# A change to a kernel

A Trainium2 kernel in raw Bass. Each change is traced through the code before it is run; then its result is given, and at the end why.

## The inputs

From the reference program:

~~~python
kernel_name = 'mk_gnn_preln_d2_gnn_r8_2edf58'
~~~

The reference program's inputs, by name, type and shape:

~~~text
x: float32 [12500, 32]
src: int32 [400000]
dst: int32 [400000]
edge_attr_3: float32 [400000, 3]
edge_weight: float32 [400000]
L0_gnn_Wq: float32 [32, 32]
L0_gnn_Wk: float32 [32, 32]
L0_gnn_Wv: float32 [32, 32]
L0_gnn_Wo: float32 [32, 32]
L1_gnn_w1: float32 [1, 64]
L1_gnn_b1: float32 [64]
L1_gnn_w2: float32 [64, 384]
L1_gnn_b2: float32 [384]
~~~

## The kernel

This version passes the check below. Parts that the changes do not touch are left out, as marked.

~~~python
from contextlib import ExitStack
from math import pi, sqrt
import concourse.bass as bass
from concourse import mybir
FP32 = mybir.dt.float32
BF16 = mybir.dt.bfloat16
I32 = mybir.dt.int32
U32 = mybir.dt.uint32
ALU = mybir.AluOpType
ACT = mybir.ActivationFunctionType
AX = mybir.AxisListType
P = 128
NODES, EDGES, D = 12500, 400000, 32
HEADS, DH = 4, 8
BLOCKS = 98
NODES_PAD = P * BLOCKS
GROUP = 4
BLOCKS_UP = 100
BATCH = 5
TURNS = BLOCKS_UP // (GROUP * BATCH)
T = 54
SLOTS = 3132
CHUNKS = SLOTS // T
PAIRS = CHUNKS // 2
EDGES_PAD = P * SLOTS
TRI = 3
SIX = 2 * TRI
HALF = T // 2
GPC = T // TRI
SPC = T // SIX
ROWW = 128
SP_, SC_ = 116, 27
BB = BLOCKS + 1
PARTS = 3
STATE = 40
HC = DH + 1
SUMS = HEADS * HC
HID = 64
VU = 8
JC = 16
COLS = 32
FOLD = 7
BIG = 1.0e30
FAR = float(1 << 22)
# ... lines 45 to 48 left out
N1 = sqrt(4.0 * pi) * sqrt(3.0) / sqrt(32.0)
assert CHUNKS * T == SLOTS and 2 * PAIRS == CHUNKS and GPC * TRI == T and SP_ * SC_ * ROWW == EDGES_PAD
def spread(ap, n):
    return ap.rearrange("p (a o) -> p a o", o=1).to_broadcast([ap.shape[0], ap.shape[1], n])
def spread_front(ap, n):
    return ap.rearrange("p (o a) -> p o a", o=1).to_broadcast([ap.shape[0], n, ap.shape[1]])
def chain(engine, done, base=0):
    count = [0]
    def settle():
        engine.wait_ge(done, base + count[0])
    def step(instruction, hold=True):
        count[0] += 1
        instruction.then_inc(done, 1)
        if hold:
            settle()
    step.count, step.settle = count, settle
    return step
def pairs(engine, body):
    with engine.Fori(0, PAIRS - 1) as i:
        body(i, False)
    body(PAIRS - 1, True)
def pairs_apart(engine, body):
    body(0, True, False)
    with engine.Fori(1, PAIRS - 1) as i:
        body(i, False, False)
    body(PAIRS - 1, False, True)
def build_identity(pool, step, ident):
    step(pool.memset(ident[:, :], 0.0))
    step(pool.affine_select(out=ident[:, :], in_=ident[:, :], compare_op=ALU.not_equal, fill=1.0,
                            base=0, pattern=[[-1, P]], channel_multiplier=1))
def normalise(nc, vec, step, squares, x, h, mean, var, root_asked, root_done, asked):
    step(nc.vector.tensor_reduce(mean[:, :], x, axis=AX.X, op=ALU.add))
    step(nc.vector.tensor_scalar(mean[:, :], mean[:, :], 1.0 / D, None, ALU.mult))
    step(nc.vector.tensor_tensor(h, x, spread(mean[:, :], D), ALU.subtract))
    step(nc.vector.tensor_tensor(squares, h, h, ALU.mult))
    step(nc.vector.tensor_reduce(var[:, :], squares, axis=AX.X, op=ALU.add))
    step(nc.vector.tensor_scalar(var[:, :], var[:, :], 1.0 / D, 1e-5, ALU.mult, ALU.add))
    vec.sem_inc(root_asked, 1)
    vec.wait_ge(root_done, asked)
    step(nc.vector.reciprocal(var[:, :], var[:, :]))
    step(nc.vector.scalar_tensor_tensor(out=h, in0=h, scalar=0.0, in1=spread(var[:, :], D),
                                        op0=ALU.max, op1=ALU.mult))
def prologue(nc, a, k):
    with ExitStack() as ctx:
        sb = lambda name, shape, dt=FP32: ctx.enter_context(nc.sbuf_tensor(name, shape, dt))
        pb = lambda name, shape, dt=FP32: ctx.enter_context(nc.psum_tensor(name, shape, dt))
        sem = lambda name: ctx.enter_context(nc.semaphore(name))
# ... lines 96 to 142 left out
        with nc.Block() as block:
# ... lines 144 to 216 left out
            def _(pe):
                pe.wait_ge(onehots, 1)
                for s in range(SC_):
                    nc.tensor.matmul(psC[:, 0:BB], above[:, s, 0:P], ones[:, :], start=(s == 0), stop=False)
                    last = nc.tensor.matmul(psC[:, 0:BB], here[:, s, :], less[:, s, :], start=False, stop=(s == SC_ - 1))
                last.then_inc(counted, 1)
                pe.wait_ge(w_loaded, 16 * GROUP * 3)
                pe.wait_ge(pool_done, 3)
                with pe.Fori(0, TURNS) as i:
                    pe.wait_ge(staged, i + 1)
                    for g in range(BATCH):
                        last = nc.tensor.transpose(psT[:, (g * P) // 512, (g * P) % 512:(g * P) % 512 + P],
                                                   stage[:, g, :], ident[:, :])
                    last.then_inc(turned, 1)
                    pe.wait_ge(hT_ready, i + 1)
                    for g in range(BATCH):
                        last = nc.tensor.matmul(psM[:, g, 0:GROUP * 3 * D], hT[:, g, :],
                                                wqkv[:, :, :].rearrange("p j c -> p (j c)"), start=True, stop=True)
                    last.then_inc(projected, 1)
            @block.vector
            def _(vec):
# ... lines 238 to 305 left out
def attention(nc, a, k):
    with ExitStack() as ctx:
        sb = lambda name, shape, dt=FP32: ctx.enter_context(nc.sbuf_tensor(name, shape, dt))
        sem = lambda name: ctx.enter_context(nc.semaphore(name))
# ... lines 310 to 341 left out
        with nc.Block() as block:
            @block.sync
            def _(sp):
                base = a["dst_ext"]
                before = base[0:EDGES_PAD].rearrange("(p s) -> p s", s=SLOTS)
                def load_src(b, at):
                    sp.dma_start(src_i[b][:, :], edges("src")[:, bass.ds(at, T)]).then_inc(src_loaded[b], 16)
                load_src(0, 0)
                load_src(1, T)
                def body(i, last):
                    for b in range(2):
                        at = i * (2 * T) + b * T
                        sp.wait_ge(dst_free, i * 2 + b + 1)
                        sp.dma_start(dst_i[b][:, 0:T], before[:, bass.ds(at, T)]).then_inc(dst_loaded[b], 16)
                        sp.dma_start(dst_i[b][:, T:T1], edges("dst")[:, bass.ds(at + (T - 1), 1)], allow_slow_non_contiguous=True).then_inc(dst_loaded[b], 16)
                        sp.wait_ge(attr_free, i * 2 + b + 1)
                        sp.dma_start(attr[b][:, :, :].rearrange("p t c -> p (t c)"),
                                     a["attr"].rearrange("(p s) c -> p (s c)", s=SLOTS)[:, bass.ds(at * 3, 3 * T)]).then_inc(attr_loaded[b], 16)
                        sp.wait_ge(q_free, i * 2 + b + 1)
                        sp.dma_start(qin[b][:, :, :].rearrange("p t c -> p (t c)"),
                                     a["qexp"].rearrange("(p s) c -> p (s c)", s=SLOTS)[:, bass.ds(at * D, D * T)]).then_inc(q_loaded[b], 16)
                        sp.wait_ge(frame_ready, i * 2 + b + 1)
                        sp.dma_start(a["frame"].rearrange("(p s) c -> p (s c)", s=SLOTS)[:, bass.ds(at * 9, 9 * T)],
                                     frame[b][:, :, :].rearrange("p t c -> p (t c)")).then_inc(frame_stored[b], 16)
                        sp.wait_ge(frame_stored[b], i * 16 + 16)
                        sp.sem_inc(frame_free, 1)
                        if not last:
                            sp.wait_ge(kv_here[b], i * (16 * T) + 16 * T)
                            load_src(b, i * (2 * T) + (b + 2) * T)
                pairs(sp, body)
            @block.gpsimd
            def _(pool):
                with pool.Fori(0, PAIRS) as i:
                    for b in range(2):
                        pool.wait_ge(src_loaded[b], i * 16 + 16)
                        pool.wait_ge(kv_free, i * 2 + b + 1)
                        pool.sem_inc(chunk_begun, 1)
                        for t in range(T):
                            nc.gpsimd.indirect_dma_start(
                                kv[b][:, t, :], None, a["kv"],
                                bass.IndirectOffsetOnAxis(ap=src_i[b][:, t:t + 1].bitcast(U32), axis=0)).then_inc(kv_here[b], 16)
# ... lines 383 to 493 left out
def node_attention(nc, a, k):
    with ExitStack() as ctx:
        sb = lambda name, shape, dt=FP32: ctx.enter_context(nc.sbuf_tensor(name, shape, dt))
        pb = lambda name, shape, dt=FP32: ctx.enter_context(nc.psum_tensor(name, shape, dt))
        sem = lambda name: ctx.enter_context(nc.semaphore(name))
# ... lines 499 to 526 left out
        with nc.Block() as block:
            @block.sync
            def _(sp):
                sp.wait_ge(wo_cleared, 1)
                for j in range(GROUP):
                    sp.dma_start(wo[j * D:(j + 1) * D, j, :], a["wo"]).then_inc(wo_loaded, 16)
                for i in range(TURNS):
                    sp.wait_ge(h_ready, i + 1)
                    b0 = i * per_turn
                    sp.dma_start(a["h2"].rearrange("(p b) c -> p b c", b=BLOCKS)[:, b0:b0 + blocks_of(i), :],
                                 hs[:, b0:b0 + blocks_of(i), :]).then_inc(h_stored, 16)
                sp.wait_ge(h_stored, 16 * TURNS)
# ... lines 539 to 568 left out
            def _(pe):
                pe.wait_ge(tail_ready, 1)
                for n in range(3):
                    last = nc.tensor.transpose(psA[0:SUMS, n, :], tail[:, n, :], ident[:, :])
                last.then_inc(turned, 1)
                pe.wait_ge(carry_ready, 1)
                nc.tensor.transpose(psB[:, 0, :], peaks[:, 0:P], ident[0:SUMS, 0:SUMS])
                nc.tensor.transpose(psB[:, 1, :], totals[:, 0:P], ident[0:SUMS, 0:SUMS]).then_inc(carry_back, 1)
                pe.wait_ge(wo_loaded, 16 * GROUP)
                for i in range(TURNS):
                    pe.wait_ge(staged, i + 1)
                    for g in range(BATCH):
                        last = nc.tensor.transpose(psT[:, g // 4, (g % 4) * P:(g % 4 + 1) * P], stage[:, g, :], ident[:, :])
                    last.then_inc(stage_turned, 1)
                    pe.wait_ge(hT_ready, i + 1)
                    for g in range(BATCH):
                        last = nc.tensor.matmul(psM[:, g // 4, (g % 4) * P:(g % 4 + 1) * P], hT[:, g, :],
                                                wo[:, :, :].rearrange("p j c -> p (j c)"), start=True, stop=True)
                    last.then_inc(projected, 1)
            @block.vector
            def _(vec):
# ... lines 590 to 643 left out
def tensor_product(nc, a, k):
    with ExitStack() as ctx:
        sb = lambda name, shape, dt=FP32: ctx.enter_context(nc.sbuf_tensor(name, shape, dt))
        pb = lambda name, shape, dt=FP32: ctx.enter_context(nc.psum_tensor(name, shape, dt))
        sem = lambda name: ctx.enter_context(nc.semaphore(name))
        T1 = T + 1
        GC = SIX * COLS
# ... lines 651 to 672 left out
        radial_ready, prod_done, prod_ready, sum_ready, sum_free = (sem(n) for n in (
            "radial_ready", "prod_done", "prod_ready", "sum_ready", "sum_free"))
        ops_copied, turned_ready, turned_copied, ops_free, flags_ready, red_free, scanned, run_copied = (sem(n) for n in (
            "ops_copied", "turned_ready", "turned_copied", "ops_free", "flags_ready4", "red_free", "scanned", "run_copied"))
        seeded, vec_done, chunk_begun = sem("seeded"), sem("vec_done4"), sem("chunk_begun4")
        with nc.Block() as block:
            @block.sync
            def _(sp):
                sp.dma_start(w1[:, :], a["w1"]).then_inc(w_loaded, 16)
                sp.dma_start(b1[:, :], a["b1"]).then_inc(w_loaded, 16)
                sp.dma_start(wraw[0:HID, :], a["w2"]).then_inc(w_loaded, 16)
                sp.dma_start(wraw[HID:HID + 1, :], a["b2"]).then_inc(w_loaded, 16)
                sources = a["src"].rearrange("(p s) -> p s", s=SLOTS)
                frames = a["frame"].rearrange("(p s) c -> p (s c)", s=SLOTS)
                def load_src(b, at):
                    sp.dma_start(src_i[b][:, :], sources[:, bass.ds(at, T)]).then_inc(src_loaded[b], 16)
                def load_frame(b, at):
                    sp.dma_start(frame[b][:, :, :].rearrange("p t c -> p (t c)"), frames[:, bass.ds(at * 9, 9 * T)]).then_inc(frame_here[b], 16)
                def load_w(h, at):
                    sp.dma_start(hid[h][0:HID, :], a["wT"][bass.ds(at, HALF * P)].rearrange("(o n) -> o n", o=1).to_broadcast([HID, HALF * P])
                                 ).then_inc(w_here[h], 16)
                load_src(0, 0)
                load_src(1, T)
                load_w(0, 0)
                load_w(1, HALF * P)
                load_frame(0, 0)
                load_frame(1, T)
                def body(i, last):
                    for b in range(2):
                        c1 = i * 2 + b + 1
                        if not last:
                            sp.wait_ge(feat_here[b], i * (16 * T) + 16 * T)
                            load_src(b, i * (2 * T) + (b + 2) * T)
                        if not (last and b == 1):
                            for h in range(2):
                                sp.wait_ge(hid_free[h], c1)
                                load_w(h, i * (2 * T * P) + ((b + 1) * T + h * HALF) * P)
                        if not last:
                            sp.wait_ge(frame_free, c1)
                            load_frame(b, i * (2 * T) + (b + 2) * T)
                pairs(sp, body)
            @block.gpsimd
            def _(pool):
                with pool.Fori(0, PAIRS) as i:
                    for b in range(2):
                        pool.wait_ge(src_loaded[b], i * 16 + 16)
                        pool.wait_ge(feat_free, i * 2 + b + 1)
                        pool.sem_inc(chunk_begun, 1)
                        for t in range(T):
                            nc.gpsimd.indirect_dma_start(
                                feat[b][:, t, :], None, a["h2"],
                                bass.IndirectOffsetOnAxis(ap=src_i[b][:, t:t + 1].bitcast(U32), axis=0)).then_inc(feat_here[b], 16)
            @block.tensor
            def _(pe):
                def radial(c, g):
                    h, g0 = (0, 0) if g * TRI < HALF else (1, HALF // TRI)
                    if g == g0:
                        pe.wait_ge(hid_ready[h], c + 1)
                    pe.wait_ge(prod_done, 3 * (c * GPC + g) + 3)
                    for t in range(TRI):
                        at = ((g - g0) * TRI + t) * P
                        last_mm = nc.tensor.matmul(psR[:, g % 2, t, 0:384], hid[h][:, at:at + P], wrad[:, :], start=True, stop=True)
                    last_mm.then_inc(radial_ready, 1)
                    if (g + 1) * TRI in (HALF, T):
                        pe.wait_ge(radial_ready, c * GPC + g + 1)
                        pe.sem_inc(hid_free[h], 1)
                def sums(c, b, s):
                    r, q = (b * SPC + s) % 2, c * SPC + s
                    pe.wait_ge(sum_free, q + 1)
                    pe.wait_ge(prod_done, q * 6 + 12)
                    order = [j for j in range(FOLD, JC) if not JC // 2 <= j < JC // 2 + FOLD]
                    for n, j in enumerate(order):
                        nc.tensor.matmul(psS[:, r, 0:GC], ident[:, :], prod[r][:, j, :], start=(n == 0), stop=False)
                    pe.wait_ge(prod_ready, q + 1)
                    for j in range(FOLD):
                        last_mm = nc.tensor.matmul(psS[:, r, 0:GC], ident[:, :], prod[r][:, j, :], start=False, stop=(j == FOLD - 1))
                    last_mm.then_inc(sum_ready, 1)
                pe.wait_ge(wrad_ready, 1)
                radial(0, 0)
                radial(0, 1)
                def body(i, last):
                    for b in range(2):
                        for s in range(SPC):
                            for g in (2 * s + 2, 2 * s + 3):
                                if g < GPC:
                                    radial(i * 2 + b, g)
                                elif not (last and b == 1):
                                    radial(i * 2 + b + 1, g - GPC)
                            sums(i * 2 + b, b, s)
                pairs(pe, body)
            @block.scalar
            def _(act):
                act.wait_ge(zrow_set, 1)
                act.dma_start(a["state2"][EDGES_PAD:EDGES_PAD + 1, :], zrow[:, :]).then_inc(stored, 16)
                act.wait_ge(w_loaded, 64)
                def hidden(h, c):
                    act.wait_ge(w_here[h], c * 16 + 16)
                    nc.scalar.activation(hid[h][0:HID, :], hid[h][0:HID, :], ACT.Relu, bias=b1[:, :], scale=w1[:, :]).then_inc(hid_ready[h], 1)
                def scalars(b, c):
                    act.wait_ge(feat_here[b], (c - b) * (8 * T) + 16 * T)
                    act.wait_ge(ops_free, c + 1)
                    nc.scalar.activation(ops[b][:, :, 0:VU], feat[b][:, :, 0:VU], ACT.Copy).then_inc(ops_copied, 1)
                def turned(b, c):
                    act.wait_ge(turned_ready, c + 1)
                    nc.scalar.activation(ops[b][:, :, JC:JC + VU], ops[b][:, :, 2 * JC + VU:3 * JC], ACT.Copy, scale=-1.0).then_inc(turned_copied, 1)
                    nc.scalar.activation(ops[b][:, :, 2 * JC:2 * JC + VU], ops[b][:, :, JC + VU:2 * JC], ACT.Copy).then_inc(turned_copied, 1)
                def seed_scalars(b, c):
                    act.wait_ge(sum_free, c * SPC + SPC + 2)
                    act.wait_ge(scanned, c * 2 + 1)
                    nc.scalar.activation(seed[:, 0:VU, 1:T1], red[b][:, :, 0:VU].rearrange("p t u -> p u t"), ACT.Copy).then_inc(seeded, 1)
                def flags(c, at):
                    act.wait_ge(scanned, c * 2 + 1)
                    nc.scalar.activation(same_c[:, :, 1:T1], spread_front(k["same"][:, bass.ds(at, T)], D), ACT.Copy).then_inc(flags_ready, 1)
                def store(c, at):
                    act.wait_ge(scanned, c * 2 + 3)
                    act.wait_ge(stored, c * 16 + 16)
                    nc.scalar.activation(out[:, :, :], run[:, :, 1:T1].rearrange("p c t -> p t c"), ACT.Copy).then_inc(run_copied, 1)
                    act.wait_ge(run_copied, c + 2)
                    act.dma_start(a["state2"][0:EDGES_PAD, :].rearrange("(p s) c -> p (s c)", s=SLOTS)[:, bass.ds(at * D, T * D)],
                                  out[:, :, :].rearrange("p t c -> p (t c)")).then_inc(stored, 16)
                act.wait_ge(rows_set, 1)
                hidden(0, 0)
                hidden(1, 0)
                scalars(0, 0)
                turned(0, 0)
                def body(i, first, last):
                    for b in range(2):
                        c = i * 2 + b
                        at = i * (2 * T) + b * T
                        more = not (last and b == 1)
                        for s in range(SPC):
                            if s == 0:
                                act.wait_ge(red_free, c + 1)
                            act.wait_ge(sum_ready, c * SPC + s + 1)
                            nc.scalar.activation(red[b][:, s * SIX:(s + 1) * SIX, :].rearrange("p t c -> p (t c)"),
                                                 psS[:, (b * SPC + s) % 2, 0:GC], ACT.Copy).then_inc(sum_free, 1)
                            if s == 0 and not (first and b == 0):
                                seed_scalars(1 - b, c - 1)
                            if s == 1 and more:
                                scalars(1 - b, c + 1)
                            if s == 5 and not (first and b == 0):
                                store(c - 1, at - T)
                            if s == 5:
                                flags(c, at)
                                if more:
                                    hidden(0, c + 1)
                            if s == 7 and more:
                                turned(1 - b, c + 1)
                        if more:
                            hidden(1, c + 1)
                pairs_apart(act, body)
                seed_scalars(1, CHUNKS - 1)
                store(CHUNKS - 1, SLOTS - T)
                act.wait_ge(stored, 16 * (CHUNKS + 1))
            @block.vector
            def _(vec):
                v = nc.vector
                step = chain(vec, vec_done)
                step(v.memset(zrow[:, :], 0.0))
                vec.sem_inc(zrow_set, 1)
                for h in range(2):
                    step(v.memset(hid[h][HID:HID + 1, :], 1.0))
                step(v.memset(same_c[:, :, 0:1], 0.0))
                step(v.memset(run[:, :, T:T1], 0.0))
                vec.sem_inc(rows_set, 1)
                for primed, n in ((feat_free, 2), (prod_done, 6), (sum_free, 2), (ops_free, 2),
                                  (red_free, 2), (scanned, 1), (run_copied, 1)):
                    vec.sem_inc(primed, n)
                vec.wait_ge(w_loaded, 64)
                raw = lambda lo, n: wraw[:, lo:lo + n].rearrange("p (u v) -> p u v", u=VU)
                r11 = wraw[:, 192:384].rearrange("p (u v f) -> p u v f", u=VU, f=3)
                new = wrad[:, :].rearrange("p (u j) -> p u j", j=JC)
                along, across = new[:, VU:2 * VU, VU:JC], new[:, 2 * VU:3 * VU, VU:JC]
                for to, frm, coef in (
                        (new[:, 0:VU, 0:VU], raw(0, 64), N0 * C0),
                        (new[:, 0:VU, VU:JC], raw(64, 64), N0 * C1 / sqrt(3.0)),
                        (new[:, VU:2 * VU, 0:VU], raw(128, 64), N1 * C1 / sqrt(3.0)),
                        (new[:, 2 * VU:3 * VU, 0:VU], r11[:, :, :, 1], N1 * C1 / sqrt(6.0)),
                        (along, r11[:, :, :, 2], N1 * C2 * 2.0 / 3.0),
                        (across, r11[:, :, :, 2], -N1 * C2 / 3.0)):
                    step(v.tensor_scalar(to, frm, coef, None, ALU.mult))
                for to in (along, across):
                    step(v.scalar_tensor_tensor(out=to, in0=r11[:, :, :, 0], scalar=N1 * C0 / sqrt(3.0), in1=to, op0=ALU.mult, op1=ALU.add))
                vec.sem_inc(wrad_ready, 1)
                def components(step, b, c, n):
                    if n < 3:
                        if n == 0:
                            vec.wait_ge(feat_here[b], (c - b) * (8 * T) + 16 * T)
                            vec.wait_ge(frame_here[b], (c - b) * 8 + 16)
                        step(v.tensor_tensor(parts[:, :, n, :].rearrange("p t (i v) -> p t i v", i=3),
                                             feat[b][:, :, VU:D].rearrange("p t (v i) -> p t i v", i=3),
                                             frame[b][:, :, 3 * n:3 * n + 3].rearrange("p t (i o) -> p t i o", o=1).to_broadcast([P, T, 3, VU]), ALU.mult), hold=False)
                        return
                    step.settle()
                    if n == 3:
                        vec.wait_ge(ops_copied, c + 1)
                        vec.sem_inc(feat_free, 1)
                    term = lambda i: parts[:, :, :, i * VU:(i + 1) * VU]
                    to = ops[b][:, :, :].rearrange("p t (x j) -> p t x j", x=3)[:, :, :, VU:JC]
                    if n == 3:
                        step(v.tensor_tensor(term(0), term(0), term(1), ALU.add), hold=False)
                    else:
                        v.tensor_tensor(to, term(0), term(2), ALU.add).then_inc(turned_ready, 1)
                def products(b, c, s):
                    r, q = (b * SPC + s) % 2, c * SPC + s
                    vec.wait_ge(sum_free, q + 1)
                    for half in range(2):
                        g = 2 * s + half
                        ts = slice(g * TRI, (g + 1) * TRI)
                        vec.wait_ge(radial_ready, c * GPC + g + 1)
                        to = prod[r][:, :, :].rearrange("p j (t c) -> p t c j", c=COLS)[:, half * TRI:(half + 1) * TRI, :, :]
                        for lo, n, frm in ((0, 2 * VU, 0), (2 * VU, VU, 256), (3 * VU, VU, 256)):
                            x = max(0, lo // VU - 1)
                            v.tensor_tensor(to[:, :, lo:lo + n, :], psR[:, g % 2, :, frm:frm + n * JC].rearrange("p t (u j) -> p t u j", j=JC),
                                            ops[b][:, ts, x * JC:(x + 1) * JC].rearrange("p t (o j) -> p t o j", o=1).to_broadcast([P, TRI, n, JC]),
                                            ALU.mult).then_inc(prod_done, 1)
                def fold(b, c, s):
                    r, q = (b * SPC + s) % 2, c * SPC + s
                    vec.wait_ge(prod_done, q * 6 + 12)
                    v.tensor_tensor(prod[r][:, 0:FOLD, :], prod[r][:, 0:FOLD, :], prod[r][:, JC // 2:JC // 2 + FOLD, :], ALU.add).then_inc(prod_ready, 1)
                def finish(step, b, c, n):
                    flat = lambda x, lo, hi: x[:, lo:hi, :].rearrange("p c t -> p (c t)")
                    if n < 3:
                        if n == 0:
                            vec.wait_ge(sum_free, c * SPC + SPC + 2)
                        step(v.tensor_tensor(parts[:, :, n, :].rearrange("p t (o u) -> p t o u", o=3),
                                             red[b][:, :, (n + 1) * VU:(n + 2) * VU].rearrange("p t (o u) -> p t o u", o=1).to_broadcast([P, T, 3, VU]),
                                             frame[b][:, :, 3 * n:3 * n + 3].rearrange("p t (i o) -> p t i o", o=1).to_broadcast([P, T, 3, VU]), ALU.mult), hold=False)
                        return
                    step.settle()
                    if n == 3:
                        vec.sem_inc(frame_free, 1)
                        vec.sem_inc(red_free, 1)
                        step(v.tensor_tensor(parts[:, :, 0, :], parts[:, :, 0, :], parts[:, :, 1, :], ALU.add), hold=False)
                    elif n == 4:
                        vec.wait_ge(scanned, c * 2 + 1)
                        step(v.tensor_copy(seed[:, :, 0], run[:, :, T]), hold=False)
                        step(v.tensor_tensor(seed[:, VU:D, 1:T1].rearrange("p (u o) t -> p t o u", o=3),
                                             parts[:, :, 0, :].rearrange("p t (o u) -> p t o u", o=3),
                                             parts[:, :, 2, :].rearrange("p t (o u) -> p t o u", o=3), ALU.add), hold=False)
                    else:
                        if n == 5:
                            vec.wait_ge(seeded, c + 1)
                            vec.wait_ge(flags_ready, c + 1)
                            vec.wait_ge(run_copied, c + 1)
                        lo = (n - 5) * (D // 2)
                        v.tensor_tensor_scan(flat(run, lo, lo + D // 2), flat(same_c, lo, lo + D // 2),
                                             flat(seed, lo, lo + D // 2), 0.0, ALU.mult, ALU.add).then_inc(scanned, 1)
                for n in range(5):
                    components(step, 0, 0, n)
                vec.wait_ge(turned_copied, 2)
                base, per_chunk = step.count[0], 10
                of_finish = 6
                before = {1: (0, 1), 2: (2, 3), 3: (4,), 4: (5, 6)}
                ahead = {5: (0, 1), 6: (2, 3), 7: (4,)}
                def body(i, first, last):
                    step = chain(vec, vec_done, base + i * (2 * per_chunk) - (0 if first else of_finish))
                    for b in range(2):
                        c = i * 2 + b
                        for s in range(SPC):
                            products(b, c, s)
                            if not (first and b == 0):
                                for n in before.get(s, ()):
                                    finish(step, 1 - b, c - 1, n)
                            if not (last and b == 1):
                                for n in ahead.get(s, ()):
                                    components(step, 1 - b, c + 1, n)
                            fold(b, c, s)
                        vec.sem_inc(ops_free, 1)
                        if not (last and b == 1):
                            vec.wait_ge(turned_copied, c * 2 + 4)
                pairs_apart(vec, body)
                step = chain(vec, vec_done, base + (CHUNKS - 1) * per_chunk)
                for n in range(7):
                    finish(step, 1, CHUNKS - 1, n)
                vec.wait_ge(run_copied, CHUNKS + 1)
def node_sums(nc, a, k):
    with ExitStack() as ctx:
        sb = lambda name, shape, dt=FP32: ctx.enter_context(nc.sbuf_tensor(name, shape, dt))
        pb = lambda name, shape, dt=FP32: ctx.enter_context(nc.psum_tensor(name, shape, dt))
        sem = lambda name: ctx.enter_context(nc.semaphore(name))
        per_turn = BATCH * GROUP
        blocks_of = lambda i: min(per_turn, BLOCKS - i * per_turn)
        tail, rows = sb("tail5", [P, 2, D]), sb("rows5", [D, 2, P])
        totals = sb("totals5", [D, P + 1])
        patch = sb("patch5", [P, D])
        state = sb("state5", [P, BLOCKS, D])
        psA, psB = pb("psA5", [P, 2, P]), pb("psB5", [P, D])
        tail_ready, turned, carry_ready, carry_back, patch_here, patch_ready, patched, x_ready, x_stored, vec_done = (
            sem(n) for n in ("tail_ready5", "turned5", "carry_ready5", "carry_back5", "patch_here5", "patch_ready5",
                             "patched5", "x_ready", "x_stored", "vec_done5"))
        sums_here = [sem(f"sums_here{i}") for i in range(TURNS)]
        with nc.Block() as block:
            @block.sync
            def _(sp):
                for i in range(TURNS):
                    sp.wait_ge(x_ready, i + 1)
                    b0 = i * per_turn
                    sp.dma_start(a["out"].rearrange("(p b) c -> p b c", b=BLOCKS)[:, b0:b0 + blocks_of(i), :],
                                 state[:, b0:b0 + blocks_of(i), :]).then_inc(x_stored, 16)
                sp.wait_ge(x_stored, 16 * TURNS)
            @block.gpsimd
            def _(pool):
                nc.gpsimd.indirect_dma_start(patch[:, :], None, a["state2"], bass.IndirectOffsetOnAxis(
                    ap=k["end_i"][:, :].bitcast(U32), axis=0)).then_inc(patch_here, 16)
                pool.wait_ge(patch_ready, 1)
                nc.gpsimd.indirect_dma_start(a["state2"], bass.IndirectOffsetOnAxis(
                    ap=k["patch_i"][:, :].bitcast(U32), axis=0), patch[:, :], None,
                    bounds_check=EDGES_PAD - 1, oob_is_err=False).then_inc(patched, 16)
                pool.wait_ge(patched, 16)
                for b in range(BLOCKS):
                    nc.gpsimd.indirect_dma_start(state[:, b, :], None, a["state2"], bass.IndirectOffsetOnAxis(
                        ap=k["last_i"][:, b:b + 1].bitcast(U32), axis=0)).then_inc(sums_here[b // per_turn], 16)
            @block.tensor
            def _(pe):
                pe.wait_ge(tail_ready, 1)
                nc.tensor.transpose(psA[0:D, 0, :], tail[:, 0, :], k["ident"][:, :])
                nc.tensor.transpose(psA[0:D, 1, :], tail[:, 1, :], k["ident"][:, :]).then_inc(turned, 1)
                pe.wait_ge(carry_ready, 1)
                nc.tensor.transpose(psB[:, :], totals[:, 0:P], k["ident"][0:D, 0:D]).then_inc(carry_back, 1)
            @block.vector
            def _(vec):
                v = nc.vector
                step = chain(vec, vec_done)
                step(v.tensor_copy(tail[:, 0, :], k["run"][:, :, T]))
                step(v.tensor_copy(tail[:, 1, :], k["whole"][:, :].to_broadcast([P, D])))
                vec.sem_inc(tail_ready, 1)
                vec.wait_ge(turned, 1)
                step(v.tensor_copy(rows[:, :, :], psA[0:D, :, :]))
                step(v.memset(totals[:, 0:1], 0.0))
                step(v.tensor_tensor_scan(totals[:, 1:P + 1], rows[:, 1, :], rows[:, 0, :], 0.0, ALU.mult, ALU.add))
                vec.sem_inc(carry_ready, 1)
                vec.wait_ge(carry_back, 1)
                vec.wait_ge(patch_here, 16)
                step(v.tensor_tensor(patch[:, :], patch[:, :], psB[:, :], ALU.add))
                vec.sem_inc(patch_ready, 1)
                for i in range(TURNS):
                    b0, nb = i * per_turn, blocks_of(i)
                    at = slice(b0, b0 + nb)
                    vec.wait_ge(sums_here[i], 16 * nb)
                    step(v.tensor_tensor(state[:, at, :], state[:, at, :], k["res"][:, at, :], ALU.add))
                    vec.sem_inc(x_ready, 1)
def gnn_kernel(nc, a):
    with ExitStack() as ctx:
        sb = lambda name, shape, dt=FP32: ctx.enter_context(nc.sbuf_tensor(name, shape, dt))
        k = {
            "ident": sb("ident", [P, P]),
            "res": sb("res", [P, BLOCKS, D]),
            "q_first": sb("q_first", [P, D]),
            "last_i": sb("last_i", [P, BLOCKS], I32),
            "whole": sb("whole", [P, 1]),
            "end_i": sb("end_i", [P, 1], I32),
            "patch_i": sb("patch_i", [P, 1], I32),
        }
        prologue(nc, a, k)
        k["same"] = sb("same_all", [P, SLOTS])
        with ExitStack() as states:
            k["peak"] = states.enter_context(nc.sbuf_tensor("peak", [P, HEADS, T + 1], FP32))
            k["sums"] = states.enter_context(nc.sbuf_tensor("sums", [P, SUMS, T + 1], FP32))
            attention(nc, a, k)
            node_attention(nc, a, k)
        k["run"] = sb("run", [P, D, T + 1])
        tensor_product(nc, a, k)
        node_sums(nc, a, k)
def kernel(x, src, dst, edge_attr_3, edge_weight, L0_gnn_Wq, L0_gnn_Wk, L0_gnn_Wv, L0_gnn_Wo,
           L1_gnn_w1, L1_gnn_b1, L1_gnn_w2, L1_gnn_b2):
    import numpy as np
    import concourse.bacc as bacc
    from concourse.bass_utils import run_bass_kernel_spmd
    def padded(array, rows, value=0):
        array = np.asarray(array)
        fill = np.full((rows - array.shape[0],) + array.shape[1:], value, array.dtype)
        return np.ascontiguousarray(np.concatenate([array, fill]))
    dst_pad = padded(dst, EDGES_PAD, NODES)
    weights = padded(edge_weight, EDGES_PAD).reshape(P, SLOTS)
    arrays = {
        "x": padded(x, NODES_PAD),
        "src": padded(src, EDGES_PAD),
        "dst": dst_pad,
        "dst_ext": np.concatenate([np.full(1, -1, dst_pad.dtype), dst_pad]),
        "dst_rows": dst_pad.reshape(-1, ROWW),
        "samples": np.ascontiguousarray(dst_pad[::ROWW].reshape(SP_, SC_)),
        "attr": padded(edge_attr_3, EDGES_PAD, 1),
        "wT": np.ascontiguousarray(weights.T).reshape(-1),
        "wq": np.asarray(L0_gnn_Wq), "wk": np.asarray(L0_gnn_Wk), "wv": np.asarray(L0_gnn_Wv), "wo": np.asarray(L0_gnn_Wo),
        "w1": np.asarray(L1_gnn_w1).reshape(HID, 1), "b1": np.asarray(L1_gnn_b1).reshape(HID, 1),
        "w2": np.asarray(L1_gnn_w2), "b2": np.asarray(L1_gnn_b2).reshape(1, -1),
    }
    nc = bacc.Bacc("TRN2", target_bir_lowering=False, num_devices=1)
    a = {n: nc.dram_tensor(f"in_{n}", v.shape, mybir.dt.from_np(v.dtype), kind="ExternalInput").ap() for n, v in arrays.items()}
    for name, shape in (("kv", (NODES_PAD, 2 * D)), ("q", (NODES_PAD, D)), ("qexp", (EDGES_PAD, D)), ("ptr", (NODES_PAD, 2)),
                        ("state", (EDGES_PAD + 2, STATE)), ("h2", (NODES_PAD, D)), ("frame", (EDGES_PAD, 9)), ("state2", (EDGES_PAD + 1, D))):
        a[name] = nc.dram_tensor(f"scratch_{name}", shape, FP32, kind="Internal").ap()
    a["out"] = nc.dram_tensor("out_x", (NODES_PAD, D), FP32, kind="ExternalOutput").ap()
    gnn_kernel(nc, a)
    result = run_bass_kernel_spmd(nc, [{f"in_{n}": v for n, v in arrays.items()}], core_ids=[0])
    return result.results[0]["out_x"][:NODES]
~~~

## The check

Each version is built for the chip and then run in the instruction-level simulator with its race detector on. The run must end, and the outputs must be finite and agree with the reference within bounds. A version can fail by a data race, a semaphore race, a deadlock, NaN or inf, wrong values, a read of memory that it has not written, or a refusal by the build. The simulator fills memory that was never written with NaN and refuses most reads of bytes that still belong to an earlier tile.

## Change 1, to the kernel above

~~~diff
--- before.py
+++ after.py
@@ -876,6 +876,8 @@
                 def products(b, c, s):
                     r, q = (b * SPC + s) % 2, c * SPC + s
                     vec.wait_ge(sum_free, q + 1)
+                    if s == 0:
+                        vec.wait_ge(turned_ready, c + 1)
                     for half in range(2):
                         g = 2 * s + half
                         ts = slice(g * TRI, (g + 1) * TRI)
@@ -883,6 +885,8 @@
                         to = prod[r][:, :, :].rearrange("p j (t c) -> p t c j", c=COLS)[:, half * TRI:(half + 1) * TRI, :, :]
                         for lo, n, frm in ((0, 2 * VU, 0), (2 * VU, VU, 256), (3 * VU, VU, 256)):
                             x = max(0, lo // VU - 1)
+                            if s == 0 and half == 0 and x == 1:
+                                vec.wait_ge(turned_copied, c * 2 + 2)
                             v.tensor_tensor(to[:, :, lo:lo + n, :], psR[:, g % 2, :, frm:frm + n * JC].rearrange("p t (u j) -> p t u j", j=JC),
                                             ops[b][:, ts, x * JC:(x + 1) * JC].rearrange("p t (o j) -> p t o j", o=1).to_broadcast([P, TRI, n, JC]),
                                             ALU.mult).then_inc(prod_done, 1)
@@ -920,11 +924,10 @@
                                              flat(seed, lo, lo + D // 2), 0.0, ALU.mult, ALU.add).then_inc(scanned, 1)
                 for n in range(5):
                     components(step, 0, 0, n)
-                vec.wait_ge(turned_copied, 2)
                 base, per_chunk = step.count[0], 10
                 of_finish = 6
-                before = {1: (0, 1), 2: (2, 3), 3: (4,), 4: (5, 6)}
-                ahead = {5: (0, 1), 6: (2, 3), 7: (4,)}
+                before = {1: (0,), 2: (1, 2), 3: (3, 4), 4: (5,), 5: (6,)}
+                ahead = {5: (0,), 6: (1,), 7: (2, 3), 8: (4,)}
                 def body(i, first, last):
                     step = chain(vec, vec_done, base + i * (2 * per_chunk) - (0 if first else of_finish))
                     for b in range(2):
@@ -939,8 +942,6 @@
                                     components(step, 1 - b, c + 1, n)
                             fold(b, c, s)
                         vec.sem_inc(ops_free, 1)
-                        if not (last and b == 1):
-                            vec.wait_ge(turned_copied, c * 2 + 4)
                 pairs_apart(vec, body)
                 step = chain(vec, vec_done, base + (CHUNKS - 1) * per_chunk)
                 for n in range(7):
~~~

### Trace

1. Hunks in order.
 - `products`, s==0: new vector wait `turned_ready >= c+1`.
 - `products`, s==0, half 0, x==1: new wait `turned_copied >= c*2+2`, between the x==0 product and the x==1 product.
 - Prologue: `wait_ge(turned_copied, 2)` removed.
 - `before` and `ahead` spread out. finish n=3 moves from s=2 to s=3 and n=6 from s=4 to s=5. components n=3 moves to s=7 and n=4 to s=8.
 - `body`: end-of-chunk wait `turned_copied >= c*2+4` removed.
 - Buffers concerned: ops, parts, feat, seed, run, same_c, red, frame. No allocation changes.

2. Coverage of the tables. T=54, so SPC=9 and s runs 0..8; key 8 is reached. finish 0..6 and components 0..4 each appear once, in order. Steps per chunk: components 3+1=4, finish 3+1+2=6, total 10 as in `per_chunk`. The first body makes 4+6+4=14, so i=1 starts at base+14=base+20-6. After the last body, 14+27*20+16=570=57*10. The settle values remain right.

3. Is the x==0 product safe before `turned` finishes? It reads ops columns 0:16. Columns 0:8 come from `scalars`; components n=3 already waited `ops_copied >= c+1`. Columns 8:16 come from components n=4, which increments `turned_ready`, and the new wait covers it. That wait matters, since the Trainium skill's VectorE page says the DRAIN does not make a same-engine read-after-write safe. Meanwhile the scalar engine writes 16:24 and 32:40 and reads 24:32 and 40:48. No byte is shared.

4. Those columns interleave per t; could that alone count as a race? The accesses are disjoint element by element. The printed code has the same shape elsewhere: for the last chunk, in the tail, vector writes `seed[:, :, 0]` while scalar writes `seed[:, 0:VU, 1:T1]`, ordered only later by `seeded`. Disjoint bytes of `ops` in SBUF are not the same memory, so no conflict follows here.

5. Do x==1 and x==2 see finished copies? `turned` increments `turned_copied` twice per chunk. Chunk 0 needs 2, chunk 30 needs 62, chunk 57 needs 116=58*2. `turned(c+1)` cannot start before `turned_ready` c+2, so each threshold requires both copies of its chunk. Half 1 and s>0 follow the wait in vector order. Closed by `vec.wait_ge(turned_copied, c * 2 + 2)`.

6. Did the removed waits protect parts? components n=4 reads parts without a step. The next parts write is finish n=0 at s=1, or components n=0 at s=5 in chunk 0. Both follow the s==0 `turned_ready` wait, so the read has completed.

7. finish against components on parts: n=4 reads parts at s=3; n=5 settles it at s=4; components n=0 writes only at s=5, after finish n=6. With n=3 and n=4 both at s=3, n=4 begins with `step.settle()`, so the sum in part 0 has landed. components n=2 and n=3 at s=7 likewise.

8. Does the later n=4 hang the scalar engine? Scalar waits in `turned` after red copy s=7, needing `turned_ready` c+2, now produced at vector s=8 after products(8). products(8) needs `sum_free >= 9c+9`; with priming 2 that is 9c+7 copies, through s=6, already done. Its radial groups 16 and 17 are issued by the tensor engine at s=7 before sums(7); group 17 needs products of group 15, from s=7. So n=4 runs, scalar resumes, and vector then waits for `turned_copied` in the next chunk. `radial(c+1,0)` needs products of group 16 and `hidden(0,c+1)`, issued at scalar s=5. No cycle.

9. Does the later n=6 at s=5 hang it? Scalar `store(c-1)` wants `scanned >= 2c+1`, after copy s=5, which itself needs fold(5), issued after n=6. n=6 has no external wait. n=5 needs `seeded` c (scalar s=0), `flags_ready` c and `run_copied` c, both from chunk c-1. `flags(c)` overwrites same_c only at `scanned >= 2c+1`, after both scans.

10. frame_free now rises at s=3. SP issues load_w for c+1 before waiting on it, so vector reaches s=3 of c+1. The c+2 weights and frame follow; hidden(0,c+2) is wanted at scalar s=5 and the frame at vector s=5. red_free at s=3 of chunk c-1 precedes chunk c. feat_free at s=7 delays the gather only: chunk c+2 needs components c's n=3, done in chunk c-1. These all progress.

11. Ends: `turned_ready` reaches 58, which chunk 57 asks. The tail finish uses n 0..6 unchanged. The riskiest new access is the x==0 product overlapping `turned`; `turned_ready >= c+1`, `ops_copied` and disjoint columns close it, and the x==1 wait closes the rest. No fault stands, so the forecast is a pass.

Verdict before the run: it passes the check (chance of passing: 92 in 100).

### Result

The version passed the check.

## Why change 1 passed

A near version failed with a data race:

~~~text
RaceCondition: Single-core race (core 0)
READ(ops0) without proper synchronization with prior op WRITE(ops0) which is DVE instruction #2139, but this READ is only synchronized with DVE instructions through #2138.
Prior Instruction I-4536 : DVE TensorTensor wait:S[vec_done4]>=17 out=[dt.float32@ops0_set+8:[[2592, 128], [16, 162], [1, 8]]] in=[dt.float32@parts_set:[[3888, 128], [24, 162], [1, 8]], dt.float32@parts_set+16:[[3888, 128], [24, 162], [1, 8]]] op=AluOpType.add  update:S[turned_ready]++1
[cut]
~~~

From that version to this one:

~~~diff
--- before.py
+++ after.py
@@ -877,4 +877,6 @@
                     r, q = (b * SPC + s) % 2, c * SPC + s
                     vec.wait_ge(sum_free, q + 1)
+                    if s == 0:
+                        vec.wait_ge(turned_ready, c + 1)
                     for half in range(2):
                         g = 2 * s + half
~~~

The likeliest place to break was the first product of each chunk. Its x==0 operand `ops[b][:, ts, x * JC:(x + 1) * JC]` spans columns 0:16 per edge. Columns 8:16 come from components n=4, which takes no `step` and only does `.then_inc(turned_ready, 1)`.

The passing kernel waited on `turned_copied` before each chunk. Since `turned` starts after `turned_ready`, that also ordered the n=4 write. The change removes those waits and puts `turned_copied` only at x==1, so the new `vec.wait_ge(turned_ready, c + 1)` alone covers the x==0 product.

The near version lacks exactly that wait. Its message names a DVE write at `ops0_set+8`, waiting `S[vec_done4]>=17` and updating `turned_ready`. Thirteen setup steps plus chunk 0's four components steps make 17, so this is chunk 0's n=4. The reader is not printed; it is likely chunk 0's first product.

The rule is that a same-engine read after write on the vector engine needs a semaphore wait or an explicit drain. The message shows it for the checker, and the Trainium skill's VectorE page says the DRAIN does not make such a read safe.

On a chip. No chip run of this version is shown, and a pass in the simulator leaves that open.

The trace in hindsight. The forecast was right. Step 3 decided it: it names columns 8:16, their writer n=4, and the new wait that covers them, which is the wait whose absence raced in the near version. The recounts hold: 14+27*20+16=570, `turned_copied` 2, 62 and 116, and 9c+7 copies before products(8). With one priming increment, `run_copied` c needs the store of chunk c-2, made in chunk c-1, as step 9 says. The pass settles for the checker step 4's doubt about interleaved columns and the no-deadlock findings of steps 8 to 10. No step rests on left-out lines.

To carry over. When a change replaces one late wait by later, narrower ones, list every producer the old wait covered transitively, same-engine writes included, and check that each earlier read still has a wait that covers its producer.
